# A change to a kernel

A Trainium2 kernel in raw Bass. Each change is traced through the code before it is run; then its result is given, and at the end why.

## The inputs

From the reference program:

~~~python
kernel_name = 'mk_vit_tower_d2_tok_img256_r4_a0c09e'
~~~

The reference program's inputs, by name, type and shape:

~~~text
x: float32 [8, 3, 128, 128]
L0_tok_Wp: float32 [768, 64]
L0_tok_bp: float32 [64]
L0_tok_W1: float32 [2, 64]
L0_tok_b1: float32 [64]
L0_tok_W2: float32 [64, 64]
L0_tok_b2: float32 [64]
L0_attn_Wq: float32 [512, 64]
L0_attn_Wk: float32 [64, 64]
L0_attn_Wv: float32 [64, 64]
L0_attn_Wo: float32 [64, 512]
L0_ffn_attention_mask: float32 [8, 1, 1, 1024]
L0_ffn_wr: float32 [64, 1]
L0_ffn_br: float32 [1]
L0_ffn_w1: float32 [64, 256]
L0_ffn_b1: float32 [256]
L0_ffn_w2: float32 [256, 64]
L0_ffn_b2: float32 [64]
L1_attn_edge_index: int32 [2, 16384]
L1_attn_edge_attr: float32 [16384, 3]
L1_attn_Wq: float32 [64, 64]
L1_attn_bq: float32 [64]
L1_attn_Wk: float32 [64, 64]
L1_attn_bk: float32 [64]
L1_attn_Wv: float32 [64, 64]
L1_attn_bv: float32 [64]
L1_attn_Wo: float32 [64, 64]
L1_attn_bo: float32 [64]
L1_attn_We: float32 [3, 8]
L1_attn_be: float32 [8]
L1_ffn_router_w: float32 [8, 64]
L1_ffn_w1: float32 [8, 64, 64]
L1_ffn_b1: float32 [8, 64]
L1_ffn_w2: float32 [8, 64, 64]
L1_ffn_b2: float32 [8, 64]
~~~

## The kernel

This version passes the check below. Parts that the changes do not touch are left out, as marked.

~~~python
import numpy as np
import concourse.bass as bass
from concourse import mybir
from contextlib import ExitStack
P = 128
BATCH, CH, SIDE, PATCH = 8, 3, 128, 16
NP = SIDE // PATCH
TOK = NP * NP
D = 64
HEADS = 8
HD = D // HEADS
EXPERTS = 8
HID = 4 * D
KX = CH * PATCH * PATCH // P
SC0 = 1.0 / float(np.sqrt(np.float32(8)))
SC0_INV = float(np.nextafter(np.float32(1) / np.float32(SC0), np.float32(4)))
FIELDS = {
    "wp": [("Wp", P, KX * D)],
    "pos": [("posW2", D + 2, D), ("posW1", 3, D), ("grid", 3, P)],
    "ident": [("ident", P, P), ("col_idx", P, 1), ("row_pow", P, 2)],
    "heads": [("Wq0", P, 4 * D), ("Wk0", P, D)],
    "attn0": [("WoT", P, 4 * D)],
# ... lines 23 to 31 left out
TWICE = ("both", "expert")
def width(group):
    return sum(n for _, _, n in FIELDS[group])
def vit_tower(nc, I, packs, out):
# ... lines 36 to 39 left out
    ALU = mybir.AluOpType
    ACT = mybir.ActivationFunctionType
    X = mybir.AxisListType.X
    NT = BATCH * TOK
    SLOTS = NT // P
    HALF = NT // 2
    EDGES = I["L1_attn_edge_index"].shape[1]
    ROWE = EDGES // P
    KSEL = max(1, TOK // 2) - 1
    EPS = 1e-5
    WARM = 12
    EXPO = 127
    ABSENT = D * EXPO
    ctx = ExitStack()
    with ctx:
        def sb(name, shape, dt=fp32):
            return ctx.enter_context(nc.sbuf_tensor(name, shape, dt))
        def sem(name):
            return ctx.enter_context(nc.semaphore(name))
        pack = {g: sb(f"pack_{g}", [P, width(g)]) for g in FIELDS}
        at = {}
# ... lines 61 to 71 left out
        w1f, b2f, ones_row, wr, br, b1f = at["w1f"], at["b2f"], at["ones_row"], at["wr"], at["br"], at["b1f"]
        w2f = at["w2f"].rearrange("p (k d) -> p k d", d=D)
        eye2, earlier = at["eye2"], at["earlier"]
        WqP = at["Wq1"].rearrange("d (g n) -> d g n", g=2)
        WkP = at["Wk1"].rearrange("d (g n) -> d g n", g=2)
        Wv1, Wo1, bv_rep, bo_rep, WeB, bq1, bk1 = (at[n] for n in ("Wv1", "Wo1", "bv_rep", "bo_rep", "We", "bq1", "bk1"))
# ... lines 78 to 88 left out
        mean64 = sb("mean64", [P, P])
        centre = sb("centre", [P, P])
        eps = sb("eps", [P, 1])
        bq_scaled = sb("bq_scaled", [P, 2])
        G = sb("G", [P, HEADS, D])
# ... lines 94 to 111 left out
        posh = sb("posh", [D + 2, P])
        hT = [sb(f"hT{i}", [P, HALF]) for i in range(3)]
        sq = [sb(f"sq{i}", [P, HALF]) for i in range(4)]
        lv = [sb(f"lv{i}", [P, HALF]) for i in range(4)]
        rs = [sb(f"rs{i}", [P, HALF]) for i in range(4)]
        xC = [sb(f"xC{i}", [P, HALF]) for i in range(4)]
        xS = sb("xS", [P, HALF])
        resT = sb("resT", [P, HALF])
        resT3 = sb("resT3", [P, HALF])
        row_sum = sb("row_sum", [D, 2])
        Wo1c = sb("Wo1c", [D, D])
        bo1c = sb("bo1c", [1, D])
        bo_col = sb("bo_col", [P, 2])
        wB = sb("wB", [P, 4, TOK])
        gateB = sb("gateB", [P, HALF])
        yG = sb("yG", [P, HALF])
        q0 = sb("q0", [P, 2, 4, HALF])
        v0 = sb("v0", [P, 2, HALF])
        M0 = sb("M0", [P, SLOTS, D])
        ahead_h = sb("ahead_h", [P, 4, TOK], bf16)
        h4 = sb("h4", [P, SLOTS, D])
        top0 = sb("top0", [P, 3, SLOTS, HEADS])
        top_parts = sb("top_parts", [P, SLOTS, 2, HEADS], bf16)
        shift = sb("shift", [P, HEADS])
        E0 = sb("E0", [P, SLOTS, HEADS, TOK])
        WoS = sb("WoS", [P, SLOTS, HEADS, D])
        hid = sb("hid", [P, 2, NT])
        wdiag = sb("wdiag", [P, 4, TOK])
# ... lines 140 to 144 left out
        vB = sb("vB", [P, BATCH, 4, 2 * (HD + 1)])
        top1 = sb("top1", [P, SLOTS, HEADS])
        E1 = sb("E1", [P, SLOTS, HEADS, TOK])
        ET = sb("ET", [P, SLOTS, 4, P])
        rden = sb("rden", [P, SLOTS, HEADS])
        ctxn = sb("ctxn", [P, SLOTS, D])
# ... lines 151 to 169 left out
        psum = ctx.enter_context(nc.psum_tensor("psum", [P, 8, 512], fp32))
        B = [psum[:, i, :] for i in range(8)]
# ... lines 172 to 175 left out
        s_warm, const_edge, const_l1, const_moe = (sem(n) for n in ("warm_ready", "const_edge", "const_l1", "const_moe"))
# ... lines 177 to 189 left out
                                               sem("v0_ready"))
        s_sc0, s_mx0, s_sub0, s_exp0 = sem("scores0_ps"), sem("max0_done"), sem("shifted0_ps"), sem("exp0_done")
        s_top = sem("max0_parts_ready")
        s_shift, s_wosa, s_gbar = sem("shift_ready"), sem("wos1_ready_act"), sem("gate_bar_ready")
        s_sum0, s_rinv, s_wos, s_wosd = sem("sum0_done"), sem("rinv_ready"), sem("wos_ready"), sem("wos_ready_dve")
        s_m0, s_m0_ev, s_o0 = sem("mix0_ps"), sem("mix0_ready"), sem("attn0_ps")
        s_wr, s_hid, s_gelu, s_y = sem("weights_ps"), sem("hid_ps"), sem("gelu_ready"), sem("ffn_ps")
        s_cmp, s_rank, s_gate, s_yg, s_res = (sem("ahead_ready"), sem("rank_ps"), sem("gate_ready"), sem("gated_ready"),
                                              sem("residual_ready"))
        s_h2, s_woc, s_boc, s_boc_ev = sem("h2_ready"), sem("wo1_centred"), sem("bias_col_ps"), sem("bias_col_ready")
        s_vec = sem("vector_step")
        s_q1, s_q1_ev, s_k1, s_k1_ev = sem("q1_ps"), sem("q1_ready"), sem("k1_ps"), sem("k1_ready")
        s_v1, s_v1_ev = sem("v1_ps"), sem("v1_ready")
        s_sc1, s_mx1, s_sub1, s_exp1 = sem("scores1_ps"), sem("max1_done"), sem("shifted1"), sem("exp1_done")
        s_q1_v = sem("q1_ready_dve")
        s_et, s_et_ev_a, s_et_ev_v, s_av = sem("ET_ps"), sem("ET_ready_act"), sem("ET_ready_dve"), sem("ctx_ps")
        s_ctx, s_ctxT, s_ctxT_ev, s_res3 = sem("ctx_ready"), sem("ctxT_ps"), sem("ctxT_ready"), sem("residual3_ready")
        s_lg, s_lgd, s_lgt, s_comb = sem("logits_ps"), sem("logit_gap"), sem("logit_tanh"), sem("comb_ready")
        s_eh, s_eg, s_cr, s_gs = sem("expert_hid_ps"), sem("expert_gelu"), sem("comb_rep_ps"), sem("expert_scaled")
        s_bar, s_rwb = sem("bar_ready"), sem("router_ready")
        s_ct, s_ct_ev, s_fin, s_yT_v, s_yT_a, s_yR, s_out_v, s_out_a = sem("combT_ps"), sem("combT_ready"), sem("moe_ps"), sem("result_dve"), sem("result_act"), sem("result_rows_ps"), sem("out_dve"), sem("out_act")
        s_c3, s_c3_ev = sem("comb3T_ps"), sem("comb3T_ready")
        C3 = B[3][0:3 * EXPERTS, 0:NT // 2].bitcast(bf16)
        out_v = out.rearrange("(c s b) t d -> s (b t) c d", c=2, s=2)
        h4_v = h4[:, :, :].rearrange("p (c s) d -> p s c d", c=2)
        HALVES = (slice(0, P), slice(P, HALF))
        HCS, VS = {1: (7, 4), 2: (0, 1), 3: (6, 1)}, {1: (0, 1), 2: (2, 4), 3: (2, 3)}
        block = ctx.enter_context(nc.Block())
        def bc(ap, axis, n):
            u = ap.unsqueeze(axis)
            shape = list(u.shape)
            shape[axis] = n
            return u.broadcast_to(shape)
        @block.sync
        def _(sp):
            def load(dst, src, s):
                sp.dma_start(dst, src).then_inc(s, 16)
            load(pack["wp"][:, :], packs["wp"], in_wp)
            load(pack["heads"][:, :], packs["heads"], in_heads)
            for i in range(3):
                load(Xt[:, :, 2 * i:2 * i + 2, :], packs["x"][:, :, 2 * i:2 * i + 2, :], in_x[i])
            load(pack["both"][:, :], bc(packs["both"][0:D, :], 0, 2), in_both)
            load(pack["attn0"][:, :], packs["attn0"], in_attn0)
            load(pack["mid"][:, :], packs["mid"], in_mid)
# ... lines 234 to 239 left out
        def _(pool):
            gp = nc.gpsimd
            gp.iota(iota16[:, :, :], [[1, 16], [0, P]], base=0, channel_multiplier=0,
                    allow_small_or_imprecise_dtypes=True).then_inc(const_edge, 1)
            gp.memset(mean64[:, :], 0.0).then_inc(s_blk, 1)
            pool.wait_ge(s_blk, 1)
            for c in range(2):
                half = slice(c * D, (c + 1) * D)
                gp.memset(mean64[half, half], 1.0 / D).then_inc(s_blk, 1)
                pool.wait_ge(s_blk, c + 2)
            gp.memset(eps[:, :], EPS).then_inc(s_blk, 1)
            pool.wait_ge(in_ident, 16)
            gp.tensor_copy(row_pow[:, :], row_pow_f).then_inc(const_edge, 1)
            gp.tensor_copy(ident_h[:, :], ident).then_inc(const_moe, 1)
            gp.memset(ones_h[:, :], 1.0).then_inc(const_l1, 1)
            gp.memset(biasP[:, :, :], 0.0).then_inc(const_l1, 1)
            gp.memset(attr[:, :], 1.0).then_inc(const_l1, 1)
            gp.memset(vB[:, :, :, :], 0.0).then_inc(const_l1, 1)
            pool.wait_ge(const_l1, 4)
            for u in range(2):
                gp.memset(vB[u * TOK:(u + 1) * TOK, :, :, u * (HD + 1) + HD:u * (HD + 1) + HD + 1], 1.0).then_inc(const_l1, 1)
                pool.wait_ge(const_l1, 5 + u)
            pool.wait_ge(s_wsum, 2)
            gp.tensor_scalar(wmean[:, 0:KX], wsum[:, 0:KX], 1.0 / D, None, ALU.mult).then_inc(s_wmean, 1)
# ... lines 264 to 269 left out
            def scaled_Wo(s):
                pool.wait_ge(s_rinv, s + 1)
                for u in ((0, 1), (0,), (0,), (1,))[s]:
                    gp.tensor_tensor(WoS[:, s, 4 * u:4 * u + 4, :].rearrange("p (b n) d -> p b n d", b=2),
                                     bc(WoT[:, 2 * u:2 * u + 2, :], 1, 2),
                                     bc(top0[:, 2, s, 4 * u:4 * u + 4].rearrange("p (b n) -> p b n", b=2), 3, D),
                                     ALU.mult).then_inc(s_wos, 1)
# ... lines 277 to 284 left out
            for c in range(2):
                half = slice(c * D, (c + 1) * D)
                gp.tensor_copy(rwB[half, c * EXPERTS:(c + 1) * EXPERTS], rwT[half, :]).then_inc(s_rwb, 1)
            pool.wait_ge(s_rwb, 3)
            pool.wait_ge(s_edge, 1)
# ... lines 290 to 294 left out
            pool.wait_ge(s_x, 3)
            gp.tensor_tensor(resT[:, :], hT[1][:, :], xC[1][:, :], ALU.add).then_inc(s_res, 1)
            pool.wait_ge(in_moe, 16)
            gp.tensor_copy(sel3[:, :, :].rearrange("k q m -> k (q m)"), at["sel3"]).then_inc(const_moe, 1)
            gp.tensor_scalar(bar[:, :, :], earlier8, -2e-38, None, ALU.mult).then_inc(s_bar, 1)
            pool.wait_ge(s_yg, 2)
            pool.wait_ge(s_res, 1)
            gp.tensor_tensor(hT[2][:, :], resT[:, :], yG[:, :], ALU.add).then_inc(s_h2, 1)
            pool.wait_ge(s_hm_ev, 1)
            pool.wait_ge(s_h2, 1)
            gp.tensor_tensor(hM[:, :], hT[2][:, :], meanT[:, :], ALU.add).then_inc(s_h2, 1)
            pool.wait_ge(s_x, 7)
            pool.wait_ge(s_h2, 2)
            gp.tensor_tensor(resT3[:, :], hM[:, :], xC[3][:, :], ALU.add).then_inc(s_res3, 1)
        @block.scalar
        def _(act):
# ... lines 311 to 315 left out
            def deviation_first():
                act.wait_ge(s_hc, 1)
                for cols, done in zip(HALVES, (s_sq_a, s_sq)):
                    sc.activation(sq[0][:, cols], B[1][:, cols], ACT.Square).then_inc(done, 1)
                act.wait_ge(s_blk, 4)
                for cols, V, ready, done in zip(HALVES, (B[2], B[4]), (s_var_a, s_var), (s_lv_a, s_lv)):
                    act.wait_ge(ready, 1)
                    sc.activation(lv[0][:, cols], V[:, cols], ACT.Ln, bias=eps[:, 0:1]).then_inc(done, 1)
                for cols, ready, done in zip(HALVES, (s_lv_a, s_lv), (s_rs_a, s_rs)):
                    act.wait_ge(ready, 1)
                    sc.activation(rs[0][:, cols], lv[0][:, cols], ACT.Exp, scale=-0.5).then_inc(done, 1)
            def deviation_halves(k):
                done = 2 * k - 1
                for h, cols in enumerate(HALVES):
                    act.wait_ge(s_hc, done + h + 1)
                    if k == 3:
                        act.wait_ge(s_boc_ev, 1)
                        sc.activation(sq[k][:, cols], B[HCS[k][h]][:, cols], ACT.Square, bias=bo_col[:, 1:2]).then_inc(s_sq, 1)
                    else:
                        sc.activation(sq[k][:, cols], B[HCS[k][h]][:, cols], ACT.Square).then_inc(s_sq, 1)
                def log_variance(h, cols):
                    act.wait_ge(s_var, done + h + 1)
                    sc.activation(lv[k][:, cols], B[VS[k][h]][:, cols], ACT.Ln, bias=eps[:, 0:1]).then_inc(s_lv, 1)
                def root(h, cols):
                    act.wait_ge(s_lv, done + h + 1)
                    sc.activation(rs[k][:, cols], lv[k][:, cols], ACT.Exp, scale=-0.5).then_inc(s_rs, 1)
                if k == 3:
                    for h, cols in enumerate(HALVES):
                        log_variance(h, cols)
                        root(h, cols)
                else:
                    for h, cols in enumerate(HALVES):
                        log_variance(h, cols)
                    for h, cols in enumerate(HALVES):
                        root(h, cols)
            act.wait_ge(s_posh, 1)
            sc.activation(posh[0:D, :], B[4][0:D, 0:P], ACT.Relu).then_inc(s_posh_ev, 1)
            act.wait_ge(s_g, 1)
            sc.activation(G[:, 0:HEADS:2, :], B[6][:, 0:256].rearrange("p (q c) -> p q c", c=D), ACT.Copy).then_inc(s_g_ev, 1)
            sc.activation(G[:, 1:HEADS:2, :], B[5][:, 0:256].rearrange("p (q c) -> p q c", c=D), ACT.Copy).then_inc(s_g_ev, 1)
            deviation_first()
            act.wait_ge(s_xs, 2)
            sc.activation(hT[0][:, :], B[1][:, 0:HALF], ACT.Copy).then_inc(s_h, 1)
            for u in range(2):
                act.wait_ge(s_q0, 2 * u + 1)
                sc.activation(q0[:, 0, 2 * u:2 * u + 2, :], B[4 + u][:, :].rearrange("p (q t) -> p q t", q=2),
                              ACT.Copy).then_inc(s_q0_a, 1)
            act.wait_ge(s_v0, 1)
            sc.activation(v0[:, :, :], psum[:, 2:4, 0:HALF], ACT.Copy).then_inc(s_v0_ev, 1)
            def mixed(s):
                act.wait_ge(s_m0, s + 1)
                sc.activation(M0[:, s, :], B[2 * s][:, 0:D], ACT.Copy).then_inc(s_m0_ev, 1)
            act.wait_ge(s_shift, 1)
            for i in range(HEADS):
# ... lines 370 to 385 left out
            act.wait_ge(in_mid, 16)
            sc.activation(bq_scaled[:, :], bq1, ACT.Copy, scale=SC0).then_inc(s_bq, 1)
            deviation_halves(1)
            sc.preload_act_table(ACT.Gelu_apprx_tanh)
# ... lines 390 to 394 left out
            act.wait_ge(s_attrT, 1)
            sc.activation(attrT[:, :], B[7][0:4, 0:TOK], ACT.Copy).then_inc(s_attrT_ev, 1)
            deviation_halves(2)
            act.wait_ge(s_hm, 1)
            sc.activation(meanT[:, :], B[3][:, 0:HALF], ACT.Copy).then_inc(s_hm_ev, 1)
            act.wait_ge(s_bq, 1)
            for c, g, ready in ((0, 0, 1), (1, 0, 4), (1, 1, 4)):
                act.wait_ge(s_q1, ready)
                sc.activation(qT1[:, g, c * HALF:(c + 1) * HALF], B[4 + 2 * c][:, g * HALF:(g + 1) * HALF],
                              ACT.Identity, bias=bq_scaled[:, g:g + 1], scale=SC0).then_inc(s_q1_ev, 1)
            def exp1(s):
                act.wait_ge(s_sub1, s + 1)
                sc.activation(E1[:, s, :, :], E1[:, s, :, :], ACT.Exp).then_inc(s_exp1, 1)
            def et_copy(s):
                act.wait_ge(s_et, s + 1)
                bank = B[2 + s % 2]
                sc.activation(ET[:, s, :, :].rearrange("p q n -> p (q n)"), bank[:, :], ACT.Copy).then_inc(s_et_ev_a, 1)
            exp1(0)
            exp1(1)
            et_copy(0)
            exp1(2)
            et_copy(1)
            exp1(3)
            et_copy(2)
            for j in range(2):
                act.wait_ge(s_ctxT, j + 1)
                bank = (B[7], B[0])[j]
                sc.activation(ctxT[:, :].rearrange("p (c t) -> p c t", c=2)[:, :, j * P:(j + 1) * P],
                              bank[0:D, 0:HALF].rearrange("p (c t) -> p c t", c=2), ACT.Copy).then_inc(s_ctxT_ev, 1)
            deviation_halves(3)
            sc.preload_act_table(ACT.Gelu)
            act.wait_ge(in_moe, 16)
            for q in range(4):
                if q == 2:
                    act.wait_ge(s_lgd, 1)
                    sc.activation(lgt[:, :, :], lgd[:, :, :], ACT.Tanh, scale=0.5).then_inc(s_lgt, 1)
                act.wait_ge(s_eh, q // 2 + 1)
                first, at_ = 4 + q // 2 * 2, q % 2 * HALF
                sc.activation(ge[:, q, :].rearrange("p (c t) -> p c t", c=2), psum[:, first:first + 2, at_:at_ + HALF],
                              ACT.Gelu, bias=b1e[:, q:q + 1]).then_inc(s_eg, 1)
            act.wait_ge(s_ct, 1)
            sc.activation(combT[:, :], B[2][0:EXPERTS, :], ACT.Copy).then_inc(s_ct_ev, 1)
            act.wait_ge(s_fin, 1)
            sc.activation(yT[:, 0, :], B[0][:, 0:P], ACT.Identity, bias=bo_col[:, 0:1]).then_inc(s_yT_a, 1)
            act.wait_ge(s_yR, 1)
            sc.activation(h4_v[:, 0, :, :], B[2][:, 0:P].rearrange("p (c d) -> p c d", c=2), ACT.Copy).then_inc(s_out_a, 1)
            act.wait_ge(s_out_v, 1)
            act.dma_start(out_v[1], h4_v[:, 1, :, :]).then_inc(out_done, 16)
        @block.vector
        def _(dve):
            ve = nc.vector
            step = [0]
            def link(ins):
                step[0] += 1
                ins.then_inc(s_vec, 1)
                dve.wait_ge(s_vec, step[0])
            ve.memset(warm[:, :], 0.0).then_inc(s_warm, 1)
            ve.memset(posh[D:D + 2, :], 1.0).then_inc(s_warm, 1)
            def centred(dst, src, sums, n):
                ve.tensor_reduce(sums, src, X, ALU.add).then_inc(s_wsum, 1)
                dve.wait_ge(s_wsum, n)
                ve.scalar_tensor_tensor(dst, bc(sums, len(src.shape) - 1, D), -1.0 / D, src, ALU.mult, ALU.add).then_inc(s_wpc, 1)
            dve.wait_ge(in_pos, 16)
            centred(posc[:, :].unsqueeze(1), posW2.unsqueeze(1), wsum[0:D + 2, KX:KX + 1], 1)
# ... lines 459 to 468 left out
            def hot(k):
                ve.tensor_tensor(onehot[:, 16 * k:16 * k + 16, :], bc(idb[:, k, :], 1, 16), iota16[:, :, :],
                                 ALU.is_equal).then_inc(s_hot, 1)
# ... lines 472 to 476 left out
            dve.wait_ge(s_blk, 3)
            ve.tensor_tensor(centre[:, :], ident, mean64[:, :], ALU.subtract).then_inc(s_centre, 1)
            def normal_first():
                dve.wait_ge(s_hc, 1)
                dve.wait_ge(s_sq, 1)
                for cols, ready, done in zip(HALVES, (s_rs_a, s_rs), (s_x_a, s_x)):
                    dve.wait_ge(ready, 1)
                    ve.tensor_tensor(xC[0][:, cols], B[1][:, cols], rs[0][:, cols], ALU.mult).then_inc(done, 1)
            def normal_halves(k):
                for h, cols in enumerate(HALVES):
                    dve.wait_ge(s_hc, 2 * k + h)
                    dve.wait_ge(s_rs, 2 * k + h)
                    ve.tensor_tensor(xC[k][:, cols], B[HCS[k][h]][:, cols], rs[k][:, cols], ALU.mult).then_inc(s_x, 1)
            normal_first()
            for c in range(2):
# ... lines 492 to 499 left out
            def softmax0_max(s):
                S = psum[:, 2 * s:2 * s + 2, 0:HALF].rearrange("p m (q t) -> p m q t", t=TOK)
                dve.wait_ge(s_sc0, s + 1)
                ve.tensor_reduce(top0[:, 0, s, :].rearrange("p (m q) -> p m q", m=2), S, X, ALU.max,
                                 negate=True).then_inc(s_mx0, 1)
            def softmax0_sum(s):
                dve.wait_ge(s_exp0, s + 1)
                ve.tensor_reduce(top0[:, 1, s, :], E0[:, s, :, :], X, ALU.add).then_inc(s_sum0, 1)
                dve.wait_ge(s_sum0, s + 1)
                ve.reciprocal(top0[:, 2, s, :], top0[:, 1, s, :]).then_inc(s_rinv, 1)
# ... lines 510 to 532 left out
            for b in range(2):
                old, new = (h.rearrange("p (j b n) -> p j b n", j=2, n=TOK)[:, :, b, :] for h in (hT[0], hT[1]))
                ins = ve.tensor_tensor(new, old, B[1 + 4 * b][:, 0:P].rearrange("p (j n) -> p j n", j=2), ALU.add)
            ins.then_inc(s_h, 1)
            dve.wait_ge(s_keyT, 1)
            link(ve.tensor_reduce(edge[:, 0:1], B[2][0:TOK, 0:P], X, ALU.max))
            link(ve.tensor_scalar(edge[:, 1:2], edge[:, 0:1], float(ABSENT), None, ALU.is_ge))
            link(ve.tensor_scalar(edge_u[:, 0:1], edge[:, 0:1], float(-ABSENT), 0.0, ALU.add, ALU.max))
            dve.sem_inc(s_edge, 1)
            dve.wait_ge(in_mid, 16)
            ve.tensor_reduce(row_sum[:, 0:1], Wo1, X, ALU.add).then_inc(s_woc, 1)
            ve.tensor_reduce(row_sum[0:1, 1:2], bo_rep[0:1, :], X, ALU.add).then_inc(s_woc, 1)
            dve.wait_ge(s_woc, 2)
            ve.scalar_tensor_tensor(Wo1c[:, :], row_sum[:, 0:1].broadcast_to([D, D]), -1.0 / D, Wo1, ALU.mult, ALU.add).then_inc(s_woc, 1)
            ve.scalar_tensor_tensor(bo1c[:, :], row_sum[0:1, 1:2].broadcast_to([1, D]), -1.0 / D, bo_rep[0:1, :], ALU.mult,
                                    ALU.add).then_inc(s_woc, 1)
            dve.wait_ge(s_boc, 1)
            ve.tensor_copy(bo_col[:, :], B[2][:, HALF:HALF + 2]).then_inc(s_boc_ev, 1)
            normal_halves(1)
            dve.wait_ge(s_wr, 1)
            dve.wait_ge(in_mid, 16)
            W = B[2][:, 0:HALF].rearrange("p (b n) -> p b n", n=TOK)
            link(ve.scalar_tensor_tensor(wdiag[:, :, :], W, br, bc(eye2, 1, 4), ALU.add, ALU.mult))
            link(ve.tensor_reduce(wcol[:, :], wdiag[:, :, :], X, ALU.add))
            link(ve.scalar_tensor_tensor(gap[:, :, :], W, br, bc(wcol[:, :], 2, TOK), ALU.add, ALU.subtract))
            dve.wait_ge(s_gbar, 1)
            ve.tensor_tensor(ahead_h[:, :, :], gap[:, :, :], bc(gate_bar[:, :], 1, 4), ALU.is_gt).then_inc(s_cmp, 1)
            link(ve.tensor_scalar(wB[:, :, :].rearrange("p b n -> p (b n)"), B[2][:, 0:HALF], br, None, ALU.add))
            dve.wait_ge(s_rank, 1)
# ... lines 562 to 567 left out
            dve.wait_ge(s_eb, 1)
            dve.wait_ge(const_l1, 2)
            ve.tensor_scalar(biasP[:, :, :].rearrange("j g (h k) -> j g h k", h=4)[:, :, :, HD:HD + 1].rearrange("j g h k -> j g (h k)"),
                             B[7][0:TOK, D:D + HEADS].rearrange("j (g h) -> j g h", g=2), edge[:, 1:2], None, ALU.mult).then_inc(s_biasP, 1)
            dve.wait_ge(s_kb, 1)
            for g in range(2):
# ... lines 574 to 578 left out
            for c in range(2):
# ... lines 580 to 584 left out
                for g in range(2):
                    dve.wait_ge(s_k1, ((1, 3), (4, 4))[c][g])
                    bank = 1 if c == 0 and g == 1 else 5 + 2 * c
                    ve.tensor_tensor(kT1[:, g, c * HALF:(c + 1) * HALF].rearrange("p (b n) -> p b n", n=TOK),
                                     B[bank][:, g * HALF:(g + 1) * HALF].rearrange("p (b n) -> p b n", n=TOK),
                                     bc(kbias[:, g, :], 1, 4), ALU.add).then_inc(s_k1_ev, 1)
            dve.wait_ge(const_l1, 6)
            def softmax1_shift(s):
                c, j = s // 2, s % 2
                S = psum[:, 4 * c:4 * c + 4, j * P:(j + 1) * P].rearrange("p q (g t) -> p q g t", t=TOK)
                top = top1[:, s, :].rearrange("p (q g) -> p q g", g=2)
                dve.wait_ge(s_sc1, c + 1)
                ve.tensor_reduce(top, S, X, ALU.max).then_inc(s_mx1, 1)
                dve.wait_ge(s_mx1, s + 1)
                ve.tensor_tensor(E1[:, s, :, :].rearrange("p (q g) t -> p q g t", g=2), S, bc(top, 3, TOK),
                                 ALU.subtract).then_inc(s_sub1, 1)
            for s in range(SLOTS):
                softmax1_shift(s)
            dve.wait_ge(s_v1, 2)
            for u in range(2):
                half = slice(u * TOK, (u + 1) * TOK)
                ins = ve.tensor_tensor(vB[half, :, :, u * (HD + 1):u * (HD + 1) + HD].rearrange("p (c b) q k -> p c b q k", c=2),
                                       psum[half, 0:2, 0:HALF].rearrange("p c (b q k) -> p c b q k", b=4, k=HD)[:, :, :, 4 * u:4 * u + 4, :],
                                       bc(bc(bv_rep[half, :].rearrange("p (q k) -> p q k", k=HD)[:, 4 * u:4 * u + 4, :], 1, 4), 1, 2),
                                       ALU.add)
            ins.then_inc(s_v1_ev, 1)
            dve.wait_ge(s_et, 4)
            ve.tensor_copy(ET[:, 3, :, :].rearrange("p q n -> p (q n)"), B[3][:, :]).then_inc(s_et_ev_v, 1)
            for j in range(2):
                sl = slice(j, SLOTS, 2)
                C = (B[4], B[5])[j][:, 0:2 * HEADS * (HD + 1)].rearrange("p (s q k) -> p s q k", s=2, k=HD + 1)
                dve.wait_ge(s_av, j + 1)
                link(ve.reciprocal(rden[:, sl, :], C[:, :, :, HD]))
                for g in range(2):
                    ins = ve.tensor_tensor(ctxn[:, sl, 32 * g:32 * g + 32].rearrange("p s (q k) -> p s q k", k=HD),
                                           C[:, :, g:HEADS:2, 0:HD], bc(rden[:, sl, g:HEADS:2], 3, HD), ALU.mult)
                ins.then_inc(s_ctx, 1)
            dve.wait_ge(s_boc_ev, 1)
            for h, cols in enumerate(HALVES):
                dve.wait_ge(s_hc, 6 + h)
                dve.wait_ge(s_rs, 6 + h)
                ve.scalar_tensor_tensor(xC[3][:, cols], B[HCS[3][h]][:, cols], bo_col[:, 1:2], rs[3][:, cols], ALU.add,
                                        ALU.mult).then_inc(s_x, 1)
            dve.wait_ge(s_lg, 1)
            link(ve.tensor_copy(lg[:, :, :].rearrange("p s e -> p (s e)"), B[2][:, 0:SLOTS * EXPERTS]))
            dve.wait_ge(in_moe, 16)
            other = bc(lg[:, :, :], 2, EXPERTS)
            own = bc(lg[:, :, :], 3, EXPERTS)
            bt = [better[:, n, :, :].rearrange("p (s e) f -> p s e f", e=EXPERTS) for n in range(2)]
# ... lines 634 to 667 left out
        def _(pe):
            mm = nc.tensor.matmul
            rows = [slice(c * D, (c + 1) * D) for c in range(2)]
            def tr(o, i, n):
                return nc.tensor.transpose(o, i, ident[0:n, 0:n])
            def keep_clock(bank, n):
                for _ in range(n):
                    mm(B[bank][:, :], lhsT=warm[:, 0:P], rhs=warm[:, :], start=True, stop=True)
            pe.wait_ge(s_warm, 1)
            keep_clock(1, WARM - 2)
            def embed(q):
                for c in range(2):
                    ins = mm(B[1][rows[c], 0:HALF], lhsT=Wpc[:, q, :], rhs=Xt[:, c, q, :], start=False, stop=(q == KX - 1))
                return ins
            def last_rows(k):
                pe.wait_ge(s_hot, k // 2 + 1)
                pe.wait_ge(const_edge, 2)
                for j in range(8 * k, 8 * k + 8):
                    ins = mm(B[0][:, 2 * j:2 * j + 2], lhsT=onehot[:, j, :], rhs=row_pow[:, :], start=True, stop=True)
                ins.then_inc(s_expo, 1)
            def head_products(k):
                for c in range(2):
                    mm(B[6][rows[c], k * D:(k + 1) * D], lhsT=Wq0[0:D, k, :], rhs=Wk0[0:D, :], start=True, stop=True)
                    ins = mm(B[5][rows[c], k * D:(k + 1) * D], lhsT=Wq0[D:P, k, :], rhs=Wk0[D:P, :], start=True, stop=True)
                return ins
            def token_mean(q):
                pe.wait_ge(s_wmean, 1)
                for c in range(2):
                    ins = mm(B[3][rows[c], 0:HALF], lhsT=wmean[:, q:q + 1].broadcast_to([P, D]), rhs=Xt[:, c, q, :],
                             start=False, stop=(q == KX - 1), skip_group_check=True)
                return ins
# ... lines 699 to 723 left out
            for cols, V, ready, done in zip(HALVES, (B[2], B[4]), (s_sq_a, s_sq), (s_var_a, s_var)):
                pe.wait_ge(ready, 1)
                mm(V[:, cols], lhsT=mean64[:, :], rhs=sq[0][:, cols], start=True, stop=True).then_inc(done, 1)
            for k in range(1, 8):
                last_rows(k)
# ... lines 729 to 761 left out
            def shift0(s):
                pe.wait_ge(s_mx0, s + 1)
                pe.wait_ge(const_moe, 1)
                for part in range(2):
                    pe.wait_ge(s_top, 2 * s - 1 + part)
                    for m in range(2):
                        ins = mm(B[2 * s + m][:, 0:HALF], lhsT=ident_h[:, :], rhs=bc(top_parts[:, s, part, 4 * m:4 * m + 4], 2, TOK),
                                 start=False, stop=(part == 1), skip_group_check=True)
                ins.then_inc(s_sub0, 1)
# ... lines 771 to 784 left out
            def out0(s):
                c, j = s // 2, s % 2
                pe.wait_ge(s_m0_ev, s + 1)
                pe.wait_ge(s_v0_ev, 1)
                pe.wait_ge(s_exp0, 3)
                for b in range(2):
                    tok = slice((2 * j + b) * TOK, (2 * j + b + 1) * TOK)
                    ins = mm(B[1 + 4 * b][rows[c], j * TOK:(j + 1) * TOK], lhsT=M0[rows[b], s, :], rhs=v0[rows[b], c, tok],
                             start=True, stop=True)
                ins.then_inc(s_o0, 1)
# ... lines 795 to 819 left out
            pe.wait_ge(s_key, 1)
            tr(B[2][0:TOK, 0:P], last[:, 0, :], P).then_inc(s_keyT, 1)
            keep_clock(4, 2)
            pe.wait_ge(s_centre, 1)
            pe.wait_ge(s_h, 2)
            for h, cols in enumerate(HALVES):
                mm(B[HCS[1][h]][:, cols], lhsT=centre[:, :], rhs=hT[1][:, cols], start=True, stop=True).then_inc(s_hc, 1)
            keep_clock(5, 1)
            for h, cols in enumerate(HALVES):
                pe.wait_ge(s_sq, h + 2)
                mm(B[VS[1][h]][:, cols], lhsT=mean64[:, :], rhs=sq[1][:, cols], start=True, stop=True).then_inc(s_var, 1)
            pe.wait_ge(in_mid, 16)
            for c in range(2):
                mm(B[6][rows[c], 0:HALF], lhsT=b2f, rhs=bc(ones_row, 1, 2), start=True, stop=False)
            pe.wait_ge(s_woc, 4)
            for n, row in enumerate((bo_rep[0:1, :], bo1c[:, :])):
                for c in range(2):
                    ins = mm(B[2][rows[c], HALF + n:HALF + n + 1], lhsT=row, rhs=ones_row[:, 0:1], start=True, stop=True)
            ins.then_inc(s_boc, 1)
            token_mean(0)
            token_mean(1)
            pe.wait_ge(s_edge, 1)
            pe.wait_ge(s_boc_ev, 1)
            pe.wait_ge(s_x, 3)
            for c in range(2):
                ins = mm(B[2][rows[c], 0:HALF], lhsT=wr[rows[c], :].broadcast_to([D, D]), rhs=xC[1][rows[c], :],
                         start=True, stop=True)
            ins.then_inc(s_wr, 1)
            for k in range(2):
                for c in range(2):
                    ins = mm(B[4 * k + c][:, 0:HALF], lhsT=w1f[rows[c], k * P:(k + 1) * P],
                             rhs=xC[1][rows[c], :], start=True, stop=True)
                ins.then_inc(s_hid, 1)
            pe.wait_ge(in_attr, 16)
            pe.wait_ge(const_l1, 3)
            tr(B[7][0:4, 0:TOK], attr[:, :], TOK).then_inc(s_attrT, 1)
            def ffn_out(k):
                pe.wait_ge(s_gelu, k + 1)
                for c in range(2):
                    ins = mm(B[6][rows[c], 0:HALF], lhsT=w2f[:, k, :], rhs=hid[:, k, c * HALF:(c + 1) * HALF], start=False,
                             stop=(k == 1))
                return ins
# ... lines 862 to 864 left out
            for h, cols in enumerate(HALVES):
                mm(B[HCS[2][h]][:, cols], lhsT=centre[:, :], rhs=resT[:, cols], start=True, stop=False)
            pe.wait_ge(const_l1, 1)
            pe.wait_ge(s_cmp, 1)
            pe.wait_ge(s_gelu, 2)
# ... lines 870 to 874 left out
            pe.wait_ge(s_attrT_ev, 1)
            mm(B[7][0:TOK, D:D + HEADS], lhsT=attrT[:, :], rhs=WeB, start=True, stop=True).then_inc(s_eb, 1)
            for h, cols in enumerate(HALVES):
                pe.wait_ge(s_yg, h + 1)
                mm(B[HCS[2][h]][:, cols], lhsT=centre[:, :], rhs=yG[:, cols], start=False, stop=True).then_inc(s_hc, 1)
            pe.wait_ge(s_biasP, 1)
            for g in range(2):
# ... lines 882 to 884 left out
            for h, cols in enumerate(HALVES):
                pe.wait_ge(s_sq, h + 4)
                mm(B[VS[2][h]][:, cols], lhsT=mean64[:, :], rhs=sq[2][:, cols], start=True, stop=True).then_inc(s_var, 1)
            token_mean(3)
            token_mean(4)
# ... lines 890 to 900 left out
            def scores1(c):
                pe.wait_ge(s_q1_ev, 2 * c + 1)
                pe.wait_ge(s_q1_v, 1)
                pe.wait_ge(s_k1_ev, 2 * c + 2)
                for j in range(2):
                    for g in range(2):
                        col = (2 * j + g) * TOK
                        for hh in range(4):
                            rows_ = slice(32 * hh, 32 * hh + HD + 1)
                            for b in range(2):
                                tok = c * HALF + j * P + b * TOK
                                ins = mm(B[4 * c + hh][b * D:(b + 1) * D, col:col + TOK], lhsT=qT1[rows_, g, tok:tok + TOK],
                                         rhs=kT1[rows_, g, tok:tok + TOK], start=True, stop=True)
                ins.then_inc(s_sc1, 1)
            def values1(c):
                pe.wait_ge(s_sub1, 2)
                for b in range(4):
                    for u in range(2):
                        ins = mm(B[c][rows[u], b * D:(b + 1) * D], lhsT=xC[2][rows[c], b * TOK:(b + 1) * TOK],
                                 rhs=Wv1[rows[c], :], start=True, stop=True)
                ins.then_inc(s_v1, 1)
            def probsT(s):
                pe.wait_ge(s_exp1, s + 1)
                bank = B[2 + s % 2]
                for q in range(4):
                    ins = tr(bank[:, q * P:(q + 1) * P], E1[:, s, 2 * q:2 * q + 2, :], P)
                ins.then_inc(s_et, 1)
            def context(j):
                for c in range(2):
                    s = 2 * c + j
                    if s < 3:
                        pe.wait_ge(s_et_ev_a, s + 1)
                    else:
                        pe.wait_ge(s_et_ev_v, 1)
                    for q in range(4):
                        for b in range(2):
                            col = (c * 4 + q) * 2 * (HD + 1)
                            ins = mm((B[4], B[5])[j][b * D:(b + 1) * D, col:col + 2 * (HD + 1)],
                                     lhsT=ET[:, s, q, b * TOK:(b + 1) * TOK], rhs=vB[:, 2 * s + b, q, :], start=True, stop=True)
                ins.then_inc(s_av, 1)
            scores1(0)
            pe.wait_ge(s_k1_ev, 4)
            pe.wait_ge(s_q1_ev, 3)
            keep_clock(4, 6)
            scores1(1)
            pe.wait_ge(s_sub1, 2)
            probsT(0)
            keep_clock(3, 2)
            probsT(1)
            values1(0)
            values1(1)
            pe.wait_ge(s_et_ev_a, 1)
            keep_clock(2, 1)
            probsT(2)
            pe.wait_ge(s_sub1, 4)
            pe.wait_ge(s_h2, 1)
            mm(B[6][:, HALVES[0]], lhsT=centre[:, :], rhs=hT[2][:, HALVES[0]], start=True, stop=False, skip_group_check=True)
            pe.wait_ge(s_et_ev_a, 2)
            probsT(3)
            pe.wait_ge(s_v1_ev, 1)
            context(0)
            context(1)
            for j in range(2):
                pe.wait_ge(s_ctx, j + 1)
                for c in range(2):
                    ins = tr((B[7], B[0])[j][0:D, c * P:(c + 1) * P], ctxn[:, 2 * c + j, :], P)
                ins.then_inc(s_ctxT, 1)
                if j == 0:
                    mm(B[1][:, HALVES[1]], lhsT=centre[:, :], rhs=hT[2][:, HALVES[1]], start=True, stop=False,
                       skip_group_check=True)
            keep_clock(3, 1)
            for h, cols in enumerate(HALVES):
                pe.wait_ge(s_ctxT_ev, h + 1)
                for c in range(2):
                    ins = mm(B[HCS[3][h]][rows[c], cols], lhsT=Wo1c[:, :], rhs=ctxT[:, c * HALF + h * P:c * HALF + (h + 1) * P],
                             start=False, stop=True, skip_group_check=True)
                ins.then_inc(s_hc, 1)
            keep_clock(5, 1)
            for h, cols in enumerate(HALVES):
                pe.wait_ge(s_sq, h + 6)
                mm(B[VS[3][h]][:, cols], lhsT=mean64[:, :], rhs=sq[3][:, cols], start=True, stop=True).then_inc(s_var, 1)
            keep_clock(5, 4)
            pe.wait_ge(s_rwb, 3)
            for j in range(2):
                pe.wait_ge(s_x, 6 + j)
                ins = mm(B[2][:, 2 * j * EXPERTS:2 * (j + 1) * EXPERTS], lhsT=xC[3][:, j * P:(j + 1) * P], rhs=rwB[:, :],
                         start=True, stop=True)
            ins.then_inc(s_lg, 1)
            pe.wait_ge(in_expert, 16)
            for q in range(4):
                for c in range(2):
                    ins = mm(B[4 + q // 2 * 2 + c][:, q % 2 * HALF:(q % 2 + 1) * HALF], lhsT=w1e[rows[c], 2 * q:2 * q + 2, :],
                             rhs=xC[3][rows[c], :], start=True, stop=True)
                if q % 2 == 1:
                    ins.then_inc(s_eh, 1)
            Y = (B[0], B[1])
# ... lines 997 to 1024 left out
            for q in range(4):
                for j in range(2):
                    pe.wait_ge(s_gs, q + 1 if q < 3 else 4 + j)
                    for c in range(2):
                        ins = mm(Y[j][rows[c], 0:P], lhsT=w2e[:, q, :], rhs=gs[:, q, c * HALF + j * P:c * HALF + (j + 1) * P],
# ... lines 1030 to 1032 left out
            pe.wait_ge(s_yT_a, 1)
            tr(B[2][:, 0:P], yT[:, 0, :], P).then_inc(s_yR, 1)
            pe.wait_ge(s_yT_v, 1)
            tr(B[3][:, 0:P], yT[:, 1, :], P).then_inc(s_yR, 1)
_OUTS = [((8, 64, 64), 'float32')]
def kernel(**inputs):
# ... lines 1039 to 1043 left out
    I = {name: _np.asarray(value) for name, value in inputs.items()}
    f4 = _np.float32
    def blocks(a, axis):
        a = _np.moveaxis(a, axis, -1)
        o = _np.zeros(a.shape[:-1] + (2, 4, 32), f4)
        o[..., :HD] = a.reshape(a.shape[:-1] + (2, 4, HD))
        return o.reshape(a.shape[:-1] + (2, P))
    n = _np.arange(NP, dtype=f4) / f4(NP - 1)
    t = _np.arange(P) % TOK
    grid = _np.stack([_np.tile(_np.repeat(n, NP), 2), _np.tile(_np.tile(n, NP), 2), _np.ones(P, f4)])
# ... lines 1054 to 1063 left out
    sel3[_np.arange(3 * EXPERTS), _np.tile(e8, 3)] = 1
# ... lines 1065 to 1107 left out
        for name, rows, cols in parts:
# ... lines 1109 to 1115 left out
    for name in list(arrays):
        a = arrays.pop(name)
        arrays[f"in_{name}_dram"] = a
        packs[name] = nc.dram_tensor(f"in_{name}_dram", a.shape, _mybir.dt.from_np(a.dtype), kind="ExternalInput").ap()
    args = {}
    for name in ("L1_attn_edge_index", "L1_attn_edge_attr"):
        a = _np.ascontiguousarray(I[name])
        arrays[f"in_{name}_dram"] = a
        args[name] = nc.dram_tensor(f"in_{name}_dram", a.shape, _mybir.dt.from_np(a.dtype), kind="ExternalInput").ap()
    outs = []
    for i, (shape, dtype) in enumerate(_OUTS):
        dt = _mybir.dt.from_np(_np.dtype(dtype))
        outs.append(nc.dram_tensor(f"out_{i}_dram", shape, dt, kind="ExternalOutput").ap())
# ... lines 1129 to 1132 left out
~~~

## The check

Each version is built for the chip and then run in the instruction-level simulator with its race detector on. The run must end, and the outputs must be finite and agree with the reference within bounds. A version can fail by a data race, a semaphore race, a deadlock, NaN or inf, wrong values, a read of memory that it has not written, or a refusal by the build. The simulator fills memory that was never written with NaN and refuses most reads of bytes that still belong to an earlier tile.

## Change 1, to the kernel above

~~~diff
--- before.py
+++ after.py
@@ -121,6 +121,7 @@
         row_sum = sb("row_sum", [D, 2])
         Wo1c = sb("Wo1c", [D, D])
         bo1c = sb("bo1c", [1, D])
+        bv_col = sb("bv_col", [D, 1])
         bo_col = sb("bo_col", [P, 2])
         wB = sb("wB", [P, 4, TOK])
         gateB = sb("gateB", [P, HALF])
@@ -199,6 +200,7 @@
         s_h2, s_woc, s_boc, s_boc_ev = sem("h2_ready"), sem("wo1_centred"), sem("bias_col_ps"), sem("bias_col_ready")
         s_vec = sem("vector_step")
         s_q1, s_q1_ev, s_k1, s_k1_ev = sem("q1_ps"), sem("q1_ready"), sem("k1_ps"), sem("k1_ready")
+        s_bv, s_bv_ev = sem("value_bias_ps"), sem("value_bias_ready")
         s_v1, s_v1_ev = sem("v1_ps"), sem("v1_ready")
         s_sc1, s_mx1, s_sub1, s_exp1 = sem("scores1_ps"), sem("max1_done"), sem("shifted1"), sem("exp1_done")
         s_q1_v = sem("q1_ready_dve")
@@ -213,7 +215,7 @@
         out_v = out.rearrange("(c s b) t d -> s (b t) c d", c=2, s=2)
         h4_v = h4[:, :, :].rearrange("p (c s) d -> p s c d", c=2)
         HALVES = (slice(0, P), slice(P, HALF))
-        HCS, VS = {1: (7, 4), 2: (0, 1), 3: (6, 1)}, {1: (0, 1), 2: (2, 4), 3: (2, 3)}
+        HCS, VS = {1: (7, 4), 2: (0, 1), 3: (6, 5)}, {1: (0, 1), 2: (2, 4), 3: (2, 3)}
         block = ctx.enter_context(nc.Block())
         def bc(ap, axis, n):
             u = ap.unsqueeze(axis)
@@ -409,16 +411,25 @@
                 act.wait_ge(s_et, s + 1)
                 bank = B[2 + s % 2]
                 sc.activation(ET[:, s, :, :].rearrange("p q n -> p (q n)"), bank[:, :], ACT.Copy).then_inc(s_et_ev_a, 1)
+            act.wait_ge(const_l1, 6)
+            for c in range(2):
+                act.wait_ge(s_v1, c + 1)
+                for u in range(2):
+                    half = slice(u * TOK, (u + 1) * TOK)
+                    sc.activation(vB[half, 4 * c:4 * c + 4, :, u * (HD + 1):u * (HD + 1) + HD],
+                                  B[5][half, c * HALF:(c + 1) * HALF].rearrange("p (b q k) -> p b q k", b=4, k=HD)[:, :, 4 * u:4 * u + 4, :],
+                                  ACT.Copy).then_inc(s_v1_ev, 1)
             exp1(0)
             exp1(1)
             et_copy(0)
             exp1(2)
             et_copy(1)
             exp1(3)
-            et_copy(2)
+            act.wait_ge(s_et, 5)
+            sc.activation(ET[:, 3, 2:4, :].rearrange("p q n -> p (q n)"), B[2][:, 0:HALF], ACT.Copy).then_inc(s_et_ev_a, 1)
             for j in range(2):
                 act.wait_ge(s_ctxT, j + 1)
-                bank = (B[7], B[0])[j]
+                bank = (B[7], B[4])[j]
                 sc.activation(ctxT[:, :].rearrange("p (c t) -> p c t", c=2)[:, :, j * P:(j + 1) * P],
                               bank[0:D, 0:HALF].rearrange("p (c t) -> p c t", c=2), ACT.Copy).then_inc(s_ctxT_ev, 1)
             deviation_halves(3)
@@ -546,6 +557,8 @@
             ve.scalar_tensor_tensor(Wo1c[:, :], row_sum[:, 0:1].broadcast_to([D, D]), -1.0 / D, Wo1, ALU.mult, ALU.add).then_inc(s_woc, 1)
             ve.scalar_tensor_tensor(bo1c[:, :], row_sum[0:1, 1:2].broadcast_to([1, D]), -1.0 / D, bo_rep[0:1, :], ALU.mult,
                                     ALU.add).then_inc(s_woc, 1)
+            dve.wait_ge(s_bv, 1)
+            ve.tensor_copy(bv_col[:, :], B[5][0:D, 0:1]).then_inc(s_bv_ev, 1)
             dve.wait_ge(s_boc, 1)
             ve.tensor_copy(bo_col[:, :], B[2][:, HALF:HALF + 2]).then_inc(s_boc_ev, 1)
             normal_halves(1)
@@ -600,20 +613,14 @@
                                  ALU.subtract).then_inc(s_sub1, 1)
             for s in range(SLOTS):
                 softmax1_shift(s)
-            dve.wait_ge(s_v1, 2)
-            for u in range(2):
-                half = slice(u * TOK, (u + 1) * TOK)
-                ins = ve.tensor_tensor(vB[half, :, :, u * (HD + 1):u * (HD + 1) + HD].rearrange("p (c b) q k -> p c b q k", c=2),
-                                       psum[half, 0:2, 0:HALF].rearrange("p c (b q k) -> p c b q k", b=4, k=HD)[:, :, :, 4 * u:4 * u + 4, :],
-                                       bc(bc(bv_rep[half, :].rearrange("p (q k) -> p q k", k=HD)[:, 4 * u:4 * u + 4, :], 1, 4), 1, 2),
-                                       ALU.add)
-            ins.then_inc(s_v1_ev, 1)
+            dve.wait_ge(s_et, 3)
+            ve.tensor_copy(ET[:, 2, :, :].rearrange("p q n -> p (q n)"), B[2][:, :]).then_inc(s_et_ev_v, 1)
             dve.wait_ge(s_et, 4)
-            ve.tensor_copy(ET[:, 3, :, :].rearrange("p q n -> p (q n)"), B[3][:, :]).then_inc(s_et_ev_v, 1)
+            ve.tensor_copy(ET[:, 3, 0:2, :].rearrange("p q n -> p (q n)"), B[3][:, 0:HALF]).then_inc(s_et_ev_v, 1)
             for j in range(2):
                 sl = slice(j, SLOTS, 2)
-                C = (B[4], B[5])[j][:, 0:2 * HEADS * (HD + 1)].rearrange("p (s q k) -> p s q k", s=2, k=HD + 1)
-                dve.wait_ge(s_av, j + 1)
+                C = B[j][:, 0:2 * HEADS * (HD + 1)].rearrange("p (s q k) -> p s q k", s=2, k=HD + 1)
+                dve.wait_ge(s_av, j + 3)
                 link(ve.reciprocal(rden[:, sl, :], C[:, :, :, HD]))
                 for g in range(2):
                     ins = ve.tensor_tensor(ctxn[:, sl, 32 * g:32 * g + 32].rearrange("p s (q k) -> p s q k", k=HD),
@@ -831,10 +838,14 @@
             pe.wait_ge(in_mid, 16)
             for c in range(2):
                 mm(B[6][rows[c], 0:HALF], lhsT=b2f, rhs=bc(ones_row, 1, 2), start=True, stop=False)
+            mm(B[5][0:D, 0:1], lhsT=bv_rep, rhs=mean64[:, 0:1], start=True, stop=True).then_inc(s_bv, 1)
             pe.wait_ge(s_woc, 4)
-            for n, row in enumerate((bo_rep[0:1, :], bo1c[:, :])):
-                for c in range(2):
-                    ins = mm(B[2][rows[c], HALF + n:HALF + n + 1], lhsT=row, rhs=ones_row[:, 0:1], start=True, stop=True)
+            pe.wait_ge(s_bv_ev, 1)
+            for n, (row, W) in enumerate(((bo_rep[0:1, :], Wo1), (bo1c[:, :], Wo1c[:, :]))):
+                for c in range(2):
+                    mm(B[2][rows[c], HALF + n:HALF + n + 1], lhsT=W, rhs=bv_col[:, :], start=True, stop=False, skip_group_check=True)
+                    ins = mm(B[2][rows[c], HALF + n:HALF + n + 1], lhsT=row, rhs=ones_row[:, 0:1], start=False, stop=True,
+                             skip_group_check=True)
             ins.then_inc(s_boc, 1)
             token_mean(0)
             token_mean(1)
@@ -913,10 +924,9 @@
                                          rhs=kT1[rows_, g, tok:tok + TOK], start=True, stop=True)
                 ins.then_inc(s_sc1, 1)
             def values1(c):
-                pe.wait_ge(s_sub1, 2)
                 for b in range(4):
                     for u in range(2):
-                        ins = mm(B[c][rows[u], b * D:(b + 1) * D], lhsT=xC[2][rows[c], b * TOK:(b + 1) * TOK],
+                        ins = mm(B[5][rows[u], c * HALF + b * D:c * HALF + (b + 1) * D], lhsT=xC[2][rows[c], b * TOK:(b + 1) * TOK],
                                  rhs=Wv1[rows[c], :], start=True, stop=True)
                 ins.then_inc(s_v1, 1)
             def probsT(s):
@@ -925,49 +935,59 @@
                 for q in range(4):
                     ins = tr(bank[:, q * P:(q + 1) * P], E1[:, s, 2 * q:2 * q + 2, :], P)
                 ins.then_inc(s_et, 1)
-            def context(j):
-                for c in range(2):
-                    s = 2 * c + j
-                    if s < 3:
-                        pe.wait_ge(s_et_ev_a, s + 1)
-                    else:
-                        pe.wait_ge(s_et_ev_v, 1)
-                    for q in range(4):
-                        for b in range(2):
-                            col = (c * 4 + q) * 2 * (HD + 1)
-                            ins = mm((B[4], B[5])[j][b * D:(b + 1) * D, col:col + 2 * (HD + 1)],
-                                     lhsT=ET[:, s, q, b * TOK:(b + 1) * TOK], rhs=vB[:, 2 * s + b, q, :], start=True, stop=True)
+            def probsT_halves():
+                pe.wait_ge(s_exp1, 4)
+                pe.wait_ge(s_et_ev_v, 1)
+                for bank in (B[3], B[2]):
+                    for q in range(2):
+                        n = q if bank is B[3] else 2 + q
+                        ins = tr(bank[:, q * P:(q + 1) * P], E1[:, 3, 2 * n:2 * n + 2, :], P)
+                    ins.then_inc(s_et, 1)
+            def context(s):
+                c, j = s // 2, s % 2
+                pe.wait_ge(s_sub1, 2)
+                if s < 2:
+                    pe.wait_ge(s_et_ev_a, s + 1)
+                else:
+                    pe.wait_ge(s_et_ev_v, s - 1)
+                for q in range(4):
+                    if s == 3 and q == 2:
+                        pe.wait_ge(s_et_ev_a, 3)
+                    for b in range(2):
+                        col = (c * 4 + q) * 2 * (HD + 1)
+                        ins = mm(B[j][b * D:(b + 1) * D, col:col + 2 * (HD + 1)],
+                                 lhsT=ET[:, s, q, b * TOK:(b + 1) * TOK], rhs=vB[:, 2 * s + b, q, :], start=True, stop=True)
                 ins.then_inc(s_av, 1)
             scores1(0)
             pe.wait_ge(s_k1_ev, 4)
             pe.wait_ge(s_q1_ev, 3)
-            keep_clock(4, 6)
+            values1(0)
+            values1(1)
+            keep_clock(4, 3)
+            pe.wait_ge(s_v1_ev, 4)
             scores1(1)
             pe.wait_ge(s_sub1, 2)
             probsT(0)
-            keep_clock(3, 2)
+            keep_clock(3, 3)
             probsT(1)
-            values1(0)
-            values1(1)
-            pe.wait_ge(s_et_ev_a, 1)
-            keep_clock(2, 1)
+            context(0)
+            keep_clock(2, 2)
             probsT(2)
+            context(1)
             pe.wait_ge(s_sub1, 4)
             pe.wait_ge(s_h2, 1)
-            mm(B[6][:, HALVES[0]], lhsT=centre[:, :], rhs=hT[2][:, HALVES[0]], start=True, stop=False, skip_group_check=True)
-            pe.wait_ge(s_et_ev_a, 2)
-            probsT(3)
-            pe.wait_ge(s_v1_ev, 1)
-            context(0)
-            context(1)
+            for h, cols in enumerate(HALVES):
+                mm(B[HCS[3][h]][:, cols], lhsT=centre[:, :], rhs=hT[2][:, cols], start=True, stop=False, skip_group_check=True)
+            probsT_halves()
+            context(2)
+            context(3)
             for j in range(2):
                 pe.wait_ge(s_ctx, j + 1)
                 for c in range(2):
-                    ins = tr((B[7], B[0])[j][0:D, c * P:(c + 1) * P], ctxn[:, 2 * c + j, :], P)
+                    ins = tr((B[7], B[4])[j][0:D, c * P:(c + 1) * P], ctxn[:, 2 * c + j, :], P)
                 ins.then_inc(s_ctxT, 1)
                 if j == 0:
-                    mm(B[1][:, HALVES[1]], lhsT=centre[:, :], rhs=hT[2][:, HALVES[1]], start=True, stop=False,
-                       skip_group_check=True)
+                    keep_clock(3, 1)
             keep_clock(3, 1)
             for h, cols in enumerate(HALVES):
                 pe.wait_ge(s_ctxT_ev, h + 1)
@@ -975,11 +995,11 @@
                     ins = mm(B[HCS[3][h]][rows[c], cols], lhsT=Wo1c[:, :], rhs=ctxT[:, c * HALF + h * P:c * HALF + (h + 1) * P],
                              start=False, stop=True, skip_group_check=True)
                 ins.then_inc(s_hc, 1)
-            keep_clock(5, 1)
+            keep_clock(0, 1)
             for h, cols in enumerate(HALVES):
                 pe.wait_ge(s_sq, h + 6)
                 mm(B[VS[3][h]][:, cols], lhsT=mean64[:, :], rhs=sq[3][:, cols], start=True, stop=True).then_inc(s_var, 1)
-            keep_clock(5, 4)
+            keep_clock(0, 4)
             pe.wait_ge(s_rwb, 3)
             for j in range(2):
                 pe.wait_ge(s_x, 6 + j)
~~~

### Trace

1. The hunks in order:
- Adds the tile `bv_col` [64,1] and the semaphores `s_bv`, `s_bv_ev`.
- `HCS[3]` goes from banks (6,1) to (6,5).
- ScalarE copies the values from bank 5 into `vB` (`s_v1`, `s_v1_ev`), replaces `et_copy(2)` by half of slot 3 from bank 2, and reads ctxT from banks 7 and 4.
- VectorE evicts `bv_col` from bank 5. It loses the bias add into `vB`, takes slot 2 and half of slot 3 of `ET`, and reads the contexts from banks 0 and 1 at `s_av` 3 and 4.
- TensorE forms the value bias, folds it into `bo_col`, and writes the values to both halves of bank 5. It splits the last transposes, runs contexts per slot and moves its clock keepers.

2. Is the algebra kept? Each context row is divided by its own probability sum, so adding bv to the values equals adding Wo1ᵀ·bv after projection. `mean64[:, 0:1]` is 1/64 on rows 0-63 and 0 below, so `lhsT=bv_rep` gives bv in 64 rows. The bias matmul uses `W` as lhsT with K=64, then `row` with K=1 and `start=False`. Column 0 receives bo + Wo1ᵀbv and column 1 the centred form through `Wo1c`. The use of column 0 for the second output half is on left-out lines. The algebra holds as printed.

3. Do the bits in bank 2 survive? For each (n, c) the start matmul is followed at once by its accumulate. A later start clears bits only; the finished column keeps its data, as the Trainium skill's PSUM page states. Closed.

4. Is `bv_col` written before use, from ready inputs? TensorE has passed `pe.wait_ge(in_mid, 16)` and `s_centre`, which VectorE raises after `s_blk` 3, so all of `mean64` is there. VectorE waits `s_bv` 1; TensorE waits `s_bv_ev` 1 before reading `bv_col`. The next write of bank 5, the hidden matmul at k=1, c=1, comes after that wait. `s_bv` is raised before TensorE's `s_woc` 4 wait, and VectorE raises `s_woc` before its own wait on `s_bv`, so no cycle arises.

5. Is bank 5 free for `values1`? VectorE reads k1 for c=0, g=0 there; `pe.wait_ge(s_k1_ev, 4)` precedes `values1(0)`. `scores1(1)` overwrites bank 5 only after `s_v1_ev` 4, and ScalarE raises that semaphore 2 per c, 4 in all. `act.wait_ge(const_l1, 6)` covers the zeros and ones in `vB`. Shapes agree: [64,4,4,8] on both sides. Bank 5 is protected at entry and exit.

6. Is it also protected between the two calls? TensorE runs `values1(0)`, whose eight matmuls fill `B[5][rows[u], 0:256]`, and the last raises `s_v1` to 1. The next TensorE instructions are those of `values1(1)`, writing `B[5][rows[u], 256:512]`. The hunk deleted the only wait in that function, `pe.wait_ge(s_sub1, 2)`, and nothing stands between the calls.

7. What does ScalarE do then? At c=0 its wait is `act.wait_ge(s_v1, c + 1)`, so value 1 suffices. It then reads `B[5][half, 0:256]` for partitions 0-63 and next 64-127. The bytes differ from those being written, but bank and quadrants are the same: `rows[u]` covers both partition halves. TensorE had waited for `s_q1_ev` 3, so ScalarE's previous copies have finished and it is normally parked at this very wait. Its first read starts while the second set of eight matmuls is under way.

8. Does another semaphore order them? The first wait of TensorE on `s_v1_ev` is 4, after both calls and `keep_clock(4, 3)`. ScalarE's `const_l1` is long satisfied and says nothing about TensorE. So neither "read before `values1(1)`" nor "read after it" is enforced. The Trainium skill's PSUM page says that a TensorE write and a ScalarE read in one bank and quadrant collide even at disjoint columns, and must be semaphore-guarded by bank.

9. Would disjoint columns be tolerated? The removed form put c=0 and c=1 in banks 0 and 1 and had VectorE wait for `s_v1` 2. Elsewhere `normal_first` waits `s_sq` 1 before reading the first half of bank 1, although only the second half is still being squared; the schedule guards whole banks. This supports the finding, which itself rests on the page's rule.

10. The remaining places. `probsT(2)` overwrites bank 2 after `context(0)` has waited `s_et_ev_a` 1. `probsT_halves` overwrites bank 3 after `context(1)` waited `s_et_ev_a` 2, and bank 2 after `s_et_ev_v` 1. Its halves are in different banks and are evicted at `s_et` 4 and 5, so these two are separated where bank 5 is not. `context(3)` needs `s_et_ev_v` 2 and, from q=2, `s_et_ev_a` 3; both counts are reached.

11. Contexts: s=0 and 2 go to bank 0, s=1 and 3 to bank 1. VectorE reads bank 0 at `s_av` 3 while `context(3)` writes bank 1, and bank 1 at 4. The ctxT transposes take banks 7 and 4 after `s_sub1` 4. The centring matmuls use banks 6 and 5 after the same wait. `keep_clock(0, 1)` follows `s_ctx` 2. No further conflict is visible, and no cycle of waits.

12. Forecast: the algebra and the slot counts hold, but `values1(1)` writing bank 5 against ScalarE's c=0 read of bank 5 has no order. It is met before any later phase, and with ScalarE already waiting the overlap is expected in an ordinary run. The first failure should be a PSUM bank conflict reported as a data race.

Verdict before the run: it fails with a data race (chance of passing: 8 in 100).

### Result

The version failed with a data race.

~~~text
PsumBankConflict: PSUM bank conflict (core 0): PE WRITE(psum) and the earlier PE WRITE(psum) both use PSUM bank 5, partitions 0-31, and nothing orders them: the earlier instruction is PE instruction #337 and engine PE is only synchronized with PE instructions through #298. PSUM collision: two Tensor Engine matmuls from different row tiles (stationary operands at SBUF partitions 0 and 64, tiling mode 64x64) write the same PSUM bank quadrant (partitions 0-63 and 0-63) without ordering. The PE array runs different row tiles of one tiling mode concurrently; on trn2 this is NRT error 1004 (PSUM_COLLISION) at 4 or more fp32 columns per matmul and silently wrong sums at 1-2 columns.
Prior Instruction I-1000 :  PE Matmult out=[dt.float32@psum_set+2752:[[4096, 64], [1, 64]]] in=[dt.float32@pack_both_set+897:[[961, 64], [1, 64]], dt.float32@xC2_set+192:[[256, 64], [1, 64]]] start_tensor_calc=True stop_tensor_calc=True tile_size=(64, 64) tile_position=(0, 0) 
Current Instruction I-1002 :  PE Matmult out=[dt.float32@psum_set+2816:[[4096, 64], [1, 64]]] in=[dt.float32@pack_both_set+62401:[[961, 64], [1, 64]], dt.float32@xC2_set+16384:[[256, 64], [1, 64]]] start_tensor_calc=True stop_tensor_calc=True tile_size=(64, 64) tile_position=(64, 0) 
~~~

## Trying a fix

The message pairs two TensorE writes: prior I-1000 writes `psum_set+2752` (bank 5, column 192) from `xC2_set+192`, and current I-1002 writes `psum_set+2816` (column 256) from `xC2_set+16384`. They are the c=0, b=3 and c=1, b=0 products, with operands at partitions 0 and 64. The new `B[5][rows[u], c * HALF ...]` target put both row tiles in one bank, where `B[c]` had separated them. Queue order does not cover that. Steps 6 to 8 noticed the missing order but blamed only ScalarE's c=0 read, which is a second fault. A repair must finish `values1(0)` and ScalarE's two reads before `values1(1)`. Waiting for `s_v1_ev` 2 supplies both, since ScalarE waits for `s_v1` 1; waiting for `s_v1` 1 alone would leave the reads exposed.

~~~diff
--- before.py
+++ after.py
@@ -963,4 +963,5 @@
             pe.wait_ge(s_q1_ev, 3)
             values1(0)
+            pe.wait_ge(s_v1_ev, 2)
             values1(1)
             keep_clock(4, 3)
~~~

ScalarE raises `s_v1_ev` to 2 only after `values1(0)` has completed and both c=0 reads are done, so both bank 5 conflicts close. Increments 3 and 4 need `s_v1` 2, raised after the new wait, so the count is unambiguous. ScalarE needs only `const_l1` 6 and its earlier query copies there, so no cycle is visible. The remaining risk is a later fault hidden by the first, in the moved contexts or on left-out lines; the printed waits there appear sound. Chance of passing: 84 in 100.

The patched version passed the check.

The run confirms that waiting for `s_v1_ev` 2 removes the reported fault and that no later one was hidden; nothing was run on a chip. The patch cures it. The overlap of `values1(1)` with ScalarE's c=0 copies that it removes was not allowed in one bank. The try's sentence that a repair must finish ScalarE's two reads before `values1(1)` is too strong: a TensorE wait for `s_v1` 1 there, with ScalarE waiting for `s_v1` 2 before c=0, would put the reads after `values1(1)` and by the rule also serve. No run tested the ScalarE read pair alone.

## Why change 1 failed

The rule, from the message and the Trainium skill's PSUM page: two row tiles of one tiling mode may not write one bank and quadrant without order, and disjoint columns do not help. Before the change `B[c]` gave each row tile its own bank, so adjacent calls needed no wait. The fault is one of the chip too: these matmuls are 64 columns wide, and the page measured error 1004 from 4 columns up.

The trace in hindsight. The forecast of a data race in bank 5 came true through another pair. Step 6 decided it and holds: nothing stands between the two `values1` calls. Steps 7 and 8 then followed ScalarE's c=0 read, and the two row tiles were examined nowhere.

Step 11 is false where it says "No further conflict is visible": the two calls also conflict with each other.

The ScalarE pair is a real second fault by the PSUM page's rule. No run reported it, and the wait in the patched version closes it too. Step 2 left column 0's use for the second output half to left-out lines.

To carry over. When a change merges matmul outputs into one PSUM bank, check the partitions where each stationary operand starts: different row tiles of one tiling mode writing the same bank and quadrant need a wait or an explicit drain between them, or separate banks, even at disjoint columns.
